# A change to a kernel

A Trainium2 kernel in Tile. Each change is traced through the code before it is run; then its result is given, and at the end why.

## The inputs

From the reference program:

~~~python
kernel_name = 'mk_seq_preln_d1_jaxref_r4_7d0c1f'
~~~

The reference program's inputs, by name, type and shape:

~~~text
L0_attn_dense: float32 [4, 1024, 256]
L0_attn_adj_rows: int32 [32768]
L0_attn_adj_cols: int32 [32768]
L0_attn_adj_vals: float32 [32768]
L0_attn_wq: float32 [256, 64]
L0_attn_wk: float32 [256, 64]
L0_attn_wv_w: float32 [256, 256]
L0_attn_wv_b: float32 [256]
L0_attn_qkv_w: float32 [256, 1536]
L0_attn_out_w: float32 [512, 256]
L0_attn_out_b: float32 [256]
L0_attn_conv_w: float32 [8, 1, 33, 1]
L0_ffn_Wr: float32 [8, 256]
L0_ffn_W1: float32 [8, 1024, 256]
L0_ffn_W2: float32 [8, 256, 1024]
L0_ffn_W3: float32 [8, 1024, 256]
~~~

## The kernel

This version passes the check below. Parts that the changes do not touch are left out, as marked.

~~~python
from contextlib import ExitStack, nullcontext
import concourse.bass as bass
import concourse.tile as tile
from concourse import bass_isa, mybir
from concourse.masks import make_identity
from concourse._compat import with_exitstack
F32 = mybir.dt.float32
BF16 = mybir.dt.bfloat16
I32 = mybir.dt.int32
AF = mybir.ActivationFunctionType
ALU = mybir.AluOpType
AX = mybir.AxisListType
PSUM = bass.MemoryType.PSUM
DRAM = bass.MemoryType.DRAM
P = 128
B, N, D = 4, 1024, 256
NT = N // P
KD = D // P
H, DH, M = 8, 64, 64
NP = H // 2
GL = P // (N // M)
CK = 33
CW = P + CK - 1
E = 32768
EC = E // P
CC = 88
EG = 8
DQ = 64
PL = 2
REST = 8
KB = 22
NX, FF = 8, 1024
NF = FF // P
NR = NX - 1
REG = B * N
NS = B * N // P + NR
SP = 64
NQ = 13
TAIL = (34, 36)
ROWS = NR * REG + 8 * P
PINV = 6
EPS = 1e-5
# ... lines 43 to 63 left out
):
    nc = tc.nc
    mm = nc.tensor.matmul
    def pool(name, bufs=1, **kw):
        return tc.tile_pool(name=name, bufs=bufs, **kw)
    const = ctx.enter_context(pool("const"))
# ... lines 70 to 73 left out
    xa = const.tile([P, NT, B, D], F32, name="xa")
# ... lines 75 to 78 left out
    hw = heads.enter_context(pool("headsw", side="right"))
    eb = fresh.enter_context(pool("edgesin", side="right"))
    zero = eb.tile([P, N // 2], F32, name="zero")
    nc.gpsimd.memset(zero, 0.0)
    ident = const.tile([P, P], F32, name="ident")
    make_identity(nc, ident)
    eps = const.tile([P, 1], F32, name="eps")
    nc.gpsimd.memset(eps, EPS)
    ones = const.tile([P, P], F32, name="ones")
    nc.gpsimd.memset(ones, 1.0)
    iota_i = const.tile([P, P], I32, name="iota_i")
    nc.gpsimd.iota(iota_i, pattern=[[1, P]], base=0, channel_multiplier=0)
    iota = const.tile([P, P], F32, name="iota")
    nc.vector.tensor_copy(iota, iota_i)
    desc = const.tile([P, NX - 1], F32, name="desc")
    nc.vector.tensor_scalar(desc, iota[:, : NX - 1], -1.0, float(NX - 1), ALU.mult, ALU.add)
    identb = const.tile([P, P], BF16, name="identb")
    nc.vector.tensor_copy(identb, ident)
    def norm_stats(xt, t, what, bs):
        B = bs.stop - bs.start
        what += str(bs.start)
        mv = main.tile([P, B, 2], F32, tag="mv", name=f"mv{what}{t}", bufs=2)
        for b in range(B):
            st = main.tile([P, 6], F32, tag="st", name=f"st{what}{t}_{b}", bufs=4)
            nc.vector.bn_stats(st, xt[:, bs.start + b, :])
            nc.vector.bn_aggr(mv[:, b, :], st)
        rstd = main.tile([P, B], F32, tag="rstd", name=f"rstd{what}{t}")
        nmr = main.tile([P, B], F32, tag="nmr", name=f"nmr{what}{t}")
        std = main.tile([P, B], F32, tag="std", name=f"std{what}{t}", bufs=2)
# ... lines 108 to 111 left out
    def evac(i, dst, src, scale=None):
        if i % 2:
            if scale is None:
                nc.scalar.copy(dst, src)
            else:
                nc.scalar.activation(dst, src, AF.Copy, scale=scale)
        elif scale is None:
            nc.vector.tensor_copy(dst, src)
        else:
            nc.vector.tensor_scalar_mul(dst, src, scale)
    scattered = []
    xg = const.tile([P, NT, D], F32, name="xg")
    a_d = [dram.tile([N * N, 1], F32, name=f"a_d{i}") for i in range(PL)]
    k_d = dram.tile([N, DQ], F32, name="k_d")
    y_d = dram.tile([B * N, D], F32, name="y_d")
    meta_d = dram.tile([ROWS, 4], F32, name="meta_d")
    conv_d = dram.tile([H, P * (CW + 1)], F32, name="conv_d")
    edges_end = ctx.enter_context(ExitStack())
    ed = edges_end.enter_context(pool("edges"))
    row_lo = hw.tile([P, EC], BF16, name="row_lo")
    row_hi = hw.tile([P, EC], BF16, name="row_hi")
    last3 = hw.tile([P, 3, EC], BF16, name="last3")
    lastv = ed.tile([P, NT], F32, name="lastv")
    ar = ed.tile([P, NT], F32, name="ar")
    good = ed.tile([P, NT], F32, name="good")
    qn = ed.tile([P, NT, DQ], F32, name="qn")
    kn = ed.tile([P, NT, DQ], F32, name="kn")
    qkT = ed.tile([P, N], F32, name="qkT")
    keys = [ed.tile([P, EC], F32, name=f"key{i}") for i in range(3)]
    packed = [ed.tile([P, CC], F32, name=f"packed{i}") for i in range(3)]
    cell = ed.tile([P, CC], I32, name="cell")
    pval = ed.tile([P, CC], F32, name="pval")
    most = ed.tile([P, 1], F32, name="most")
    over = ed.tile([P, 1], I32, name="over")
    one_lo = ed.tile([P, CC // 2, 64, 2], BF16, name="one_lo")
    one_hi = ed.tile([P, 16, CC], BF16, name="one_hi")
    def split3(dst, src, tmp):
        for i in range(3):
            nc.vector.tensor_copy(dst(i), src)
            if i < 2:
                nc.vector.tensor_tensor(tmp, src, dst(i), ALU.subtract)
                src = tmp
    def edge_keys(et, rows_i, cols_i, vals, slot):
        def wide(name, dt=F32):
            return et.tile([P, EC], dt, name=name, bufs=1)
# ... lines 157 to 172 left out
        n = et.tile([P, 1], F32, name="n")
# ... lines 174 to 191 left out
        nc.vector.tensor_tensor(neg, neg, vals, ALU.mult)
        split3(lambda i: last3[:, i], neg, neg)
    def pick(keys, to):
        for key, s in zip(keys, to):
            nc.vector.max(s, key)
            nc.vector.match_replace(key, s, key, 0.0)
    def value(val, picked, b):
        _, b1, b2 = (s.bitcast(I32) for s in picked)
        nc.vector.tensor_scalar(b, b1, 0xFFFF, 16, ALU.bitwise_and, ALU.logical_shift_left)
        nc.vector.tensor_scalar(val.bitcast(I32), b2, 0xFFFF, None, ALU.bitwise_and)
        nc.vector.tensor_tensor(val.bitcast(I32), val.bitcast(I32), b, ALU.bitwise_or)
    def edge_pack(et, cs):
        w = cs.stop - cs.start
        b = et.tile([P, w], I32, tag="pb", name=f"pb{cs.start}", bufs=2)
        none = et.tile([P, w], F32, tag="none", name=f"none{cs.start}", bufs=2)
# ... lines 207 to 211 left out
        for i in range(cs.start, cs.stop):
# ... lines 213 to 218 left out
            if i and i % REST == 0:
                tc.add_manual_dep(
# ... lines 221 to 225 left out
    def edge_hots(et):
        lo, hi = et.tile([P, CC], BF16, name="lo5"), et.tile([P, CC], BF16, name="hi5")
        b = et.tile([P, CC], I32, name="hb")
        none = et.tile([P, CC], F32, name="hnone")
# ... lines 230 to 235 left out
        shape = [P, CC // 2, 64, 2]
# ... lines 237 to 240 left out
        shape = [P, 16, CC // 8, 8]
# ... lines 242 to 246 left out
    def edge_last(et, ps, gs):
        for g in gs:
            cs = slice(g * 16, g * 16 + 16)
            oh = et.tile([P, P, 16], BF16, tag="ohl", name=f"ohl{g}")
# ... lines 251 to 253 left out
            hi = et.tile([P, 16, NT], BF16, tag="hil", name=f"hil{g}")
            nc.vector.tensor_tensor(
                hi, row_hi[:, cs].unsqueeze(2).to_broadcast([P, 16, NT]),
                iotab.unsqueeze(1).to_broadcast([P, 16, NT]), ALU.is_equal,
            )
            rt = et.tile([P, 16, 3, NT], BF16, tag="rtl", name=f"rtl{g}")
            shape = [P, 16, 3, NT]
            nc.vector.tensor_tensor(
                rt, last3[:, :, cs].rearrange("p k i -> p i k").unsqueeze(3).to_broadcast(shape),
                hi.unsqueeze(2).to_broadcast(shape), ALU.mult,
            )
            pb = ps.tile([P, 512], F32, tag="ps", name=f"pl3_{g}")
            for i in range(16):
                mm(pb[:, 0 : 3 * NT], lhsT=oh[:, :, i],
                   rhs=rt[:, i].rearrange("p k h -> p (k h)"), start=(i == 0), stop=(i == 15))
            pbv = pb[:, 0 : 3 * NT].rearrange("p (k h) -> p h k", h=NT)
            if g:
                add = et.tile([P, NT], F32, tag="ladd", name=f"ladd{g}", bufs=2)
                nc.vector.tensor_reduce(add, pbv, AX.X, ALU.add)
                nc.vector.tensor_tensor(lastv, lastv, add, ALU.add)
            else:
                nc.vector.tensor_reduce(lastv, pbv, AX.X, ALU.add)
    def dot(sp, dst, g):
        m = sp.tile([P, NT, DQ], F32, tag="m", name="m", bufs=1)
        nc.vector.tensor_tensor(m, g, qn, ALU.mult)
        nc.vector.tensor_reduce(dst, m, AX.X, ALU.add)
    def direct(sp, keys, name, acc, first, last):
        def some(what, dt=F32):
            return sp.tile([P, EG], dt, tag="d" + what, name=f"d{what}{name}")
        picked = [some(f"p{i}") for i in range(3)]
        pick(keys, picked)
        b0 = picked[0].bitcast(I32)
        b, col, dv, lo, hi = some("b", I32), some("c", I32), some("v"), some("l"), some("h")
        nc.vector.tensor_scalar(col, b0, 10, N - 1, ALU.logical_shift_right, ALU.bitwise_and)
        kg = sp.tile([P, EG, DQ], F32, tag="kg", name=f"kg{name}", bufs=1)
        for i in range(EG):
            nc.gpsimd.indirect_dma_start(
                out=kg[:, i, :], out_offset=None, in_=k_d,
                in_offset=bass.IndirectOffsetOnAxis(ap=col[:, i : i + 1], axis=0),
            )
        value(dv, picked, b)
        nc.vector.tensor_scalar(b, b0, P - 1, None, ALU.bitwise_and)
        nc.vector.tensor_copy(lo, b)
        nc.vector.tensor_scalar(b, b0, 7, NT - 1, ALU.logical_shift_right, ALU.bitwise_and)
        nc.vector.tensor_copy(hi, b)
        oh = sp.tile([P, EG, P], F32, tag="oh", name=f"oh{name}", bufs=1)
        shape = [P, EG, P]
        nc.vector.tensor_tensor(
            oh, lo.unsqueeze(2).to_broadcast(shape), iota.unsqueeze(1).to_broadcast(shape),
            ALU.is_equal,
        )
        hv = sp.tile([P, EG, NT], F32, tag="hv", name=f"hv{name}")
        shape = [P, EG, NT]
        nc.vector.tensor_tensor(
            hv, hi.unsqueeze(2).to_broadcast(shape),
            iota[:, 0:NT].unsqueeze(1).to_broadcast(shape), ALU.is_equal,
        )
        nc.vector.tensor_tensor(hv, hv, dv.unsqueeze(2).to_broadcast(shape), ALU.mult)
        for i in range(EG):
            kv = sp.tile([P, NT, DQ], F32, tag="kv", name=f"kv{name}_{i}")
            shape = [P, NT, DQ]
            nc.vector.tensor_tensor(
                kv, hv[:, i, :].unsqueeze(2).to_broadcast(shape),
                kg[:, i, :].unsqueeze(1).to_broadcast(shape), ALU.mult,
            )
            mm(acc, lhsT=oh[:, i, :], rhs=kv,
               start=(first and i == 0), stop=(last and i == EG - 1))
    iotab = hw.tile([P, NT], BF16, name="iotab")
    nc.vector.tensor_copy(iotab, iota[:, 0:NT])
    iota_x = hw.tile([P, P, 16], BF16, name="iota_x")
    nc.vector.tensor_copy(iota_x, iota.unsqueeze(2).to_broadcast([P, P, 16]))
    alpha = const.tile([P, NT], F32, name="alpha")
    nalpha = const.tile([P, NT], F32, name="nalpha")
    val = [None] * NT
    def normed(enc, t):
        rstd, nmr = stats[t]
        for b in range(B):
            nc.scalar.activation(
                enc[:, b, :], x[t][:, b, :], AF.Identity, bias=nmr[:, b : b + 1],
                scale=rstd[:, b : b + 1],
            )
    def added(enc, t):
        nc.vector.tensor_tensor(
            enc, enc, xg[:, t, :].unsqueeze(1).to_broadcast([P, B, D]), ALU.add
        )
        nc.vector.scalar_tensor_tensor(x[t], enc, 2.0, x[t], ALU.mult, ALU.add)
    yT = [None] * NT
    def mixed(t, enc, tile_, ps, tag, beside=lambda: None):
        xt = x[t]
        sig, u, y = tile_("sig"), tile_("u"), tile_("enc")
        yt = late.tile([P, KD, B, P], F32, tag="T", name=f"yT{t}")
        yT[t] = yt
        halves = (slice(0, 2), slice(2, 4))
        for bs in halves:
            nc.scalar.activation(sig[:, bs], val[t][:, bs], AF.Sigmoid, scale=nalpha[:, t : t + 1])
            nc.vector.scalar_tensor_tensor(
                u[:, bs], val[t][:, bs], alpha[:, t : t + 1], enc[:, bs], ALU.mult, ALU.subtract
            )
            nc.scalar.activation(sig[:, bs], sig[:, bs], AF.Square)
        others = beside()
        for i, bs in enumerate(halves):
            nc.vector.tensor_tensor(u[:, bs], u[:, bs], sig[:, bs], ALU.mult)
            nc.vector.scalar_tensor_tensor(xt[:, bs], u[:, bs], 2.0, xt[:, bs], ALU.mult, ALU.add)
            rstd2, nmr2 = norm_stats(xt, t, "f", bs)
            for b in range(bs.start, bs.stop):
                j = b - bs.start
                nc.scalar.activation(
                    y[:, b, :], xt[:, b, :], AF.Identity, bias=nmr2[:, j : j + 1],
                    scale=rstd2[:, j : j + 1],
                )
            pt = ps.tile([P, KD, 2, P], F32, tag=tag, name=f"pty{t}_{i}")
            for k in range(KD):
                for b in range(2):
                    nc.tensor.transpose(
                        pt[:, k, b, :], y[:, bs.start + b, k * P : (k + 1) * P], ident
                    )
            evac(i, yt[:, :, bs, :], pt)
        nc.sync.dma_start(out=y_d.rearrange("(b t p) d -> p t b d", b=B, p=P)[:, t], in_=y)
        return others
    def turned(tt, xt, name, ps, tag, on=None):
        for k in range(KD):
            pt = ps.tile([P, B, P], F32, tag=tag, name=f"ptv{name}_{k}")
            for b in range(B):
                nc.tensor.transpose(pt[:, b, :], xt[:, b, k * P : (k + 1) * P], ident)
            evac(k if on is None else on, tt[:, k], pt)
        return tt
    def values(t, tt, ps, tag):
        vt = late.tile([P, B, D], F32, tag="T", name=f"val{t}")
        val[t] = vt
        pvs = []
        for b2 in range(2):
            pv = ps.tile([P, 2, D], F32, tag=tag, name=f"pval{t}_{b2}")
# ... lines 386 to 390 left out
        def bias():
            for b2 in range(2):
                nc.vector.tensor_tensor(
                    vt[:, 2 * b2 : 2 * b2 + 2, :], pvs[b2],
                    wvb.unsqueeze(1).to_broadcast([P, 2, D]), ALU.add
                )
        return bias
    with ExitStack() as at:
        wp = at.enter_context(pool("aw"))
        ps = at.enter_context(pool("aps", 4, space=PSUM))
# ... lines 401 to 404 left out
        rows_i = eb.tile([P, EC], I32, name="rows_i")
        cols_i = eb.tile([P, EC], I32, name="cols_i")
        vals = eb.tile([P, EC], F32, name="vals")
        for dst, src in ((rows_i, adj_rows), (cols_i, adj_cols), (vals, adj_vals)):
            nc.scalar.dma_start(out=dst, in_=src.rearrange("(p c) -> p c", c=EC))
        slot = eb.tile([P, EC], I32, name="slot")
        nc.gpsimd.iota(slot, pattern=[[-1, EC]], base=EC - 1 + 64, channel_multiplier=0)
        qkv_v = qkv_w.rearrange("(k p) f -> p k f", p=P)
        wqk8 = ap.tile([P, KD, 2 * H * DH], F32, name="wqk8", bufs=1)
# ... lines 414 to 421 left out
        wv8 = hw.tile([P, KD, H * DH], F32, name="wv8")
        nc.sync.dma_start(out=wv8, in_=qkv_v[:, :, 2 * H * DH :])
        d0T = wp.tile([P, KD, N], F32, name="d0T")
        band = wp.tile([P, H, CW], F32, name="band")
        wo = wp.tile([P, NP, D], F32, name="wo")
        nc.sync.dma_start(out=wo, in_=out_w.rearrange("(c p) d -> p c d", p=P))
        wqk = wp.tile([P, KD, P], F32, name="wqk")
        nc.sync.dma_start(out=wqk[:, :, 0:DQ], in_=wq.rearrange("(k p) d -> p k d", p=P))
        nc.sync.dma_start(out=wqk[:, :, DQ:], in_=wk.rearrange("(k p) d -> p k d", p=P))
        outb = wp.tile([P, D], F32, name="outb")
        nc.sync.dma_start(out=outb, in_=out_b.partition_broadcast(P))
        outbT = wp.tile([P, KD], F32, name="outbT")
        nc.sync.dma_start(out=outbT, in_=out_b.rearrange("(k p) -> p k", p=P))
        wv_sb = const.tile([P, KD, D], F32, name="wv_sb")
        nc.sync.dma_start(out=wv_sb, in_=wv_w.rearrange("(k p) d -> p k d", p=P))
        wvb = const.tile([P, D], F32, name="wvb")
        nc.sync.dma_start(out=wvb, in_=wv_b.partition_broadcast(P))
        wr_sb = const.tile([P, KD, NX], F32, name="wr_sb")
        nc.sync.dma_start(out=wr_sb, in_=wr_t.rearrange("(k p) e -> p k e", p=P))
        nc.sync.dma_start(
            out=conv_d.rearrange("h (p x) -> p h x", x=CW + 1),
            in_=zero[:, 0 : CW + 1].unsqueeze(1).to_broadcast([P, H, CW + 1]),
        )
        nc.sync.dma_start(
# ... lines 446 to 451 left out
        free = const.tile([P, ROWS // P // 8, 4], F32, name="free")
# ... lines 453 to 456 left out
        near = ap.tile([P, 4, 32], F32, name="near", bufs=1)
        nc.gpsimd.memset(near, 1.0)
        L = N // M
# ... lines 460 to 467 left out
        jbd = ap.tile([P, P], F32, name="jbd", bufs=1)
# ... lines 469 to 471 left out
        qbd = ap.tile([P, NP, B, P], F32, name="qbd", bufs=1)
        kbd = ap.tile([P, NP, P], F32, name="kbd", bufs=1)
        xbd = wp.tile([P, NP, P], F32, name="xbd")
        bbd = wp.tile([P, NP, P], F32, name="bbd")
# ... lines 476 to 478 left out
        for i in range(2):
            wt = ap.tile([P, NP, D], F32, name=f"wT{i}", bufs=1)
            wT.append(wt)
            for h2 in range(2):
                pt = ps.tile([P, 2, D], F32, tag="ps", name=f"ptw{i}_{h2}")
# ... lines 484 to 488 left out
        pool_x = psw.tile([P, B, D], F32, tag="wide", name="pool_x")
        pool_m = psz.tile([P, NP, P], F32, tag="pz", name="pool_m")[:, 0, 0:B]
        mva = ap.tile([P, B, NT, 2], F32, name="mva", bufs=1)
        rstda = const.tile([P, NT, B], F32, name="rstda")
        nmra = const.tile([P, NT, B], F32, name="nmra")
        stats = [(rstda[:, t], nmra[:, t]) for t in range(NT)]
        for b in range(B):
            for t in range(NT):
                st = main.tile([P, 6], F32, tag="st", name=f"sta{b}_{t}", bufs=4)
# ... lines 498 to 500 left out
            std = main.tile([P, NT], F32, tag="stda", name=f"stda{b}", bufs=2)
# ... lines 502 to 504 left out
            gw = ap.tile([P, 2, 4, 32], F32, tag="gw", name=f"gw{b}")
            shape = [P, 2, 4, 32]
            nc.gpsimd.tensor_tensor(
                gw, near.unsqueeze(1).to_broadcast(shape),
                rstd.rearrange("p (a i) -> p a i", i=4).unsqueeze(3).to_broadcast(shape), ALU.mult,
            )
            for t in range(NT):
                a, i = divmod(t, 4)
                mm(pool_x[32 * a : 32 * a + 32, b, :], lhsT=gw[:, a, i], rhs=x[t][:, b, :],
                   start=(i == 0 and b % 2 == 0), stop=(i == 3 and b % 2 == 1))
            for t in range(NT) if b == 0 else ():
                d0 = ap.tile([P, D], F32, tag="d0", name=f"d0_{t}")
# ... lines 517 to 519 left out
                pt = ps.tile([P, 512], F32, tag="ps", name=f"ptr{t}")[:, 0 : KD * P].rearrange(
# ... lines 521 to 529 left out
        mean_l = ap.tile([M, B], F32, name="mean_l", bufs=1)
        nc.vector.tensor_copy(mean_l, pool_m[0:M])
        pl_x = ap.tile([M, B, D], F32, name="pl_x", bufs=1)
        pT = ap.tile([P, KD, B, M], F32, name="pT", bufs=1)
        pt = ps.tile([P, KD, B, M], F32, tag="ps", name="ptl")
# ... lines 535 to 542 left out
        lane_i = wp.tile([P, 1], I32, name="lane_i")
        nc.gpsimd.iota(lane_i, pattern=[[1, 1]], base=0, channel_multiplier=1)
        low = const.tile([P, P], F32, name="low")
# ... lines 546 to 550 left out
        tok_i = const.tile([P, NT * B], I32, name="tok_i")
# ... lines 552 to 555 left out
        def picks(gs):
            for g in gs:
                pick(keys, [s[:, g * 8 : g * 8 + 8] for s in packed])
            edge_pack(ed, slice(gs.start * 8, gs.stop * 8))
        picks(range(0, 2))
        klt = ap.tile([P, NP, B, M], F32, name="klt", bufs=1)
        for c in range(NP):
            pl = ps.tile([P, 2, B * M], F32, tag="ps", name=f"pl{c}")
# ... lines 564 to 575 left out
        a2 = ap.tile([P, B * NP, M], F32, name="a2", bufs=1)
        rsum = wp.tile([P, B * NP], F32, name="rsum")
        for h2 in range(2):
            pa2 = ps.tile([P, 8, M], F32, tag="ps", name=f"pa2_{h2}")
# ... lines 580 to 582 left out
            mx = ap.tile([P, 8], F32, tag="mx", name=f"mx2_{h2}")
# ... lines 584 to 587 left out
            sm = ap.tile([P, 8], F32, tag="sm", name=f"sm2_{h2}")
# ... lines 589 to 595 left out
        pcs = psw.tile([P, 2, 512], F32, tag="wide", name="pcs")
# ... lines 597 to 600 left out
        rc = wp.tile([P, 2], F32, name="rc")
        nc.vector.tensor_reduce(rc[:, 0:1], rsum, AX.X, ALU.max)
        nc.vector.tensor_reduce(rc[:, 1:2], pcs, AX.XY, ALU.max)
        rcm = wp.tile([P, 2], F32, name="rcm")
        nc.gpsimd.partition_all_reduce(rcm, rc, P, bass_isa.ReduceOp.max)
        isc = wp.tile([P, 1], F32, name="isc")
        nc.vector.tensor_tensor(isc, rcm[:, 0:1], rcm[:, 1:2], ALU.mult)
        nc.vector.reciprocal(isc, isc)
        g1 = hw.tile([P, KD, H * M], F32, name="g1")
        g3 = hw.tile([P, KD, H * M], F32, name="g3")
        for k in range(KD):
            for dst, wt, l, scale in ((g3, wT[1], qbd[:, :, 0, :], None), (g1, wT[0], kbd, DH ** -0.5)):
                pg = ps.tile([P, NP, P], F32, tag="ps", name="pg_lm")
# ... lines 614 to 617 left out
        woT = ap.tile([P, KD, H * DH], F32, name="woT", bufs=1)
        for k in range(KD):
            pt = ps.tile([P, NP, P], F32, tag="ps", name=f"pto{k}")
# ... lines 621 to 623 left out
        wox = wp.tile([P, NP, P], F32, name="wox")
        pw = ps.tile([P, NP, P], F32, tag="ps", name="pwox")
# ... lines 626 to 630 left out
        pw = ps.tile([P, NP, P], F32, tag="ps", name="pbqk")
# ... lines 632 to 634 left out
        bqk = wp.tile([P, 1], F32, name="bqk")
# ... lines 636 to 638 left out
        a1T = ap.tile([P, NP, N], F32, name="a1T", bufs=1)
# ... lines 640 to 643 left out
        def zt(tag, name):
            return zp.tile([P, NP, P], F32, tag=tag, name=name, bufs=2 if tag in ("za", "zT") else 1)
        def prod(name, lhsT, rhs):
            pz = psz.tile([P, NP, P], F32, tag="pz", name=name)
            for c in range(NP):
                mm(pz[:, c, :], lhsT=lhsT[:, c, :], rhs=rhs[:, c, :], start=True, stop=True)
            return pz
        id13 = wp.tile([P, P], F32, name="id13")
        nc.vector.tensor_scalar(id13, ident, 13.0, None, ALU.mult)
        xT = zt("xT", "xT")
        pxt = psz.tile([P, NP, P], F32, tag="pz", name="pxt")
# ... lines 655 to 679 left out
        tok = const.tile([P, NT * B], F32, name="tok")
        own = const.tile([P, 1], F32, name="own")
        nc.vector.tensor_copy(tok, tok_i)
        nc.vector.tensor_copy(own, lane_i)
        paired = const.tile([P, 1], F32, name="paired")
        nc.vector.tensor_scalar(paired, own, float(2 * NQ), None, ALU.is_lt)
        inside = const.tile([P, 1], F32, name="inside")
        nc.vector.tensor_scalar(inside, paired, float(2 * NQ), float(-2 * NQ), ALU.mult, ALU.add)
        nc.vector.tensor_tensor(inside, inside, own, ALU.add)
        half_i = const.tile([P, 1], I32, name="half_i")
        nc.vector.tensor_scalar(half_i, lane_i, 1, None, ALU.arith_shift_right)
        which = const.tile([P, 1], F32, name="which")
# ... lines 692 to 694 left out
        spread = wp.tile([64, 2, P], F32, name="spread")
        nc.vector.memset(spread, 0.0)
        for h in range(2):
            nc.vector.tensor_scalar(
                spread[:, h, 64 * h : 64 * h + 64], ident[0:64, 0:64], -1.0, None, ALU.mult
            )
        nc.vector.tensor_scalar(lane_i, lane_i, 1, None, ALU.bitwise_and)
        lane = wp.tile([P, 1], F32, name="lane")
        nc.vector.tensor_copy(lane, lane_i)
        col2 = wp.tile([P, 2], F32, name="col2")
        nc.vector.tensor_scalar(col2, iota[:, 0:2], lane, None, ALU.is_equal)
        fan = wp.tile([P, 2, 64, 2], BF16, name="fan")
# ... lines 707 to 709 left out
        v = vp.tile([P, NT, H * DH], F32, name="v")
        for s in range(NT):
            pv = ps.tile([P, 512], F32, tag="ps", name=f"pv{s}")
# ... lines 713 to 717 left out
        def score(s):
            p1[s] = psz.tile([P, H, M], F32, tag="pz", name=f"p1_{s}")
            for k in range(KD):
                mm(p1[s].rearrange("p h m -> p (h m)"), lhsT=d0T[:, k, s * P : (s + 1) * P],
                   rhs=g1[:, k, :], start=(k == 0), stop=(k == KD - 1))
        def soft(s):
            mx = hp.tile([P, H], F32, tag="mx", name=f"mx1_{s}")
            nc.vector.tensor_reduce(mx, p1[s], AX.X, ALU.max, negate=True)
            a1 = hp.tile([P, H, M], F32, tag="a1", name=f"a1_{s}")
            sm = hp.tile([P, H], F32, tag="sm", name=f"sm1_{s}")
# ... lines 728 to 734 left out
            pt = ps.tile([P, NP, P], F32, tag="ps", name=f"pt1_{s}")
# ... lines 736 to 742 left out
        for c in range(NP):
            p3 = psw.tile([P, N], F32, tag="wide", name=f"p3_{c}")
# ... lines 745 to 749 left out
            mx3 = hp.tile([P, 1], F32, tag="mx3", name=f"mx3_{c}")
            nc.vector.tensor_reduce(mx3, p3, AX.X, ALU.max, negate=True)
            e3 = hp.tile([P, N], F32, tag="e3", name=f"e3_{c}", bufs=1)
            s3 = hp.tile([P, 1], F32, tag="s3", name=f"s3_{c}")
# ... lines 754 to 757 left out
            e3T = hp.tile([P, NT, P], F32, tag="e3T", name=f"e3T{c}", bufs=1)
            for n2 in range(2):
                pt = ps.tile([P, 4, P], F32, tag="ps", name=f"pt3_{c}_{n2}")
# ... lines 761 to 766 left out
            pb = ps.tile([P, P], F32, tag="ps", name=f"pb{c}")
# ... lines 768 to 784 left out
        for n2 in range(2):
            lo, hi = n2 * 512, n2 * 512 + 512
            for c in range(NP):
                po = ps.tile([P, 512], F32, tag="ps", name=f"po{c}_{n2}")
                mm(po, lhsT=zb[:, c, :], rhs=a1T[:, c, lo:hi], start=True, stop=False)
                for j in range(2):
                    h = 2 * c + j
                    reach = []
                    for s in range(NT):
                        o0 = s * P - CK // 2
                        a, b = max(o0, lo), min(o0 + CW, hi)
                        if a < b:
                            reach.append((s, a, b, a - o0))
                    for n, (s, a, b, j0) in enumerate(reach):
                        mm(po[64 * j : 64 * j + 64, a - lo : b - lo],
                           lhsT=v[:, s, h * DH : (h + 1) * DH], rhs=band[:, h, j0 : j0 + b - a],
                           start=False, stop=(n == len(reach) - 1))
                evac(1, a1T[:, c, lo:hi], po)
        conv.close()
        ep = at.enter_context(pool("edges2", 2))
        onesb = wp.tile([P, 1], BF16, name="onesb")
        nc.vector.memset(onesb, 1.0)
        cnt = psw.tile([P, 2, 512], F32, tag="wide", name="cnt")
        pce, pn = cnt[:, 0], cnt[:, 1]
        av = []
        def counted(cs):
            for c in cs:
                av.append(late.tile([P, N], F32, tag="T", name=f"av{c}"))
                for i in range(PL):
                    ac = cp.tile([P, N], F32, tag="ac", name=f"ac{c}_{i}") if i else av[c]
                    nc.sync.dma_start(out=ac, in_=a_v[i][:, c])
                    nz = cp.tile([P, NT, P], BF16, tag="nz", name=f"nz{c}_{i}", bufs=3)
# ... lines 817 to 824 left out
        for n2 in range(2):
            cs = slice(n2 * 512, n2 * 512 + 512)
            pq = ps.tile([P, 512], F32, tag="ps", name=f"pqk{n2}")
# ... lines 828 to 833 left out
        for n2 in range(2):
            ts = slice(n2 * 4, n2 * 4 + 4)
            pt = ps.tile([P, 4, P], F32, tag="ps", name=f"ptq{n2}")
# ... lines 837 to 845 left out
        edges = wp.tile([64, NT, 2], F32, name="edges")
        nc.scalar.copy(edges.rearrange("p t h -> p (t h)"), pce[0:64, 0:16])
        pe = ps.tile([P, 512], F32, tag="ps", name="pe")
        for h in range(2):
            mm(pe[:, 0:NT], lhsT=spread[:, h, :], rhs=edges[:, :, h], start=(h == 0), stop=(h == 1))
        less = wp.tile([P, NT], F32, name="less")
# ... lines 852 to 855 left out
        bad = wp.tile([P, NT], BF16, name="bad")
        nc.vector.tensor_scalar(bad, less, -0.5, None, ALU.is_lt)
        nc.vector.tensor_scalar(good, less, -0.5, None, ALU.is_gt)
        lo_t = ep.tile([P, CC // 2, P], BF16, name="lo_t", bufs=1)
        for g in range(0, CC // 2, 8):
            n = min(8, CC // 2 - g)
            pt = ps.tile([P, 8, P], BF16, tag="ps", name=f"plo{g}")
# ... lines 863 to 867 left out
        ptab = ps.tile([P, 512], F32, tag="ps", name="ptab")[:, 0:16].rearrange(
# ... lines 869 to 873 left out
        table = ep.tile([P, 2, 16], BF16, name="table", bufs=1)
# ... lines 875 to 878 left out
        hit = ep.tile([P, CC], F32, name="hit", bufs=1)
        for g in range(0, CC, 32):
            n = min(32, CC - g)
            pk = ps.tile([P, 32, 16], F32, tag="ps", name=f"pk{g}")
# ... lines 883 to 886 left out
            hx = ep.tile([P, 32, 16], F32, tag="hx", name=f"hx{g}")
# ... lines 888 to 892 left out
        nbad = wp.tile([P, 1], F32, name="nbad")
        nc.vector.tensor_reduce(nbad, hit, AX.X, ALU.add)
        worst = wp.tile([P, 1], F32, name="worst")
# ... lines 896 to 898 left out
        taken = ep.tile([P, CC], I32, name="taken", bufs=1)
# ... lines 900 to 903 left out
        gq = ep.tile([DQ, N], F32, name="gq", bufs=1)
        pg = [ps.tile([P, 512], F32, tag="ps", name=f"pg{n2}") for n2 in range(2)]
        for c in range(NT):
            for n2 in range(2):
                mm(pg[n2][0:DQ, :], lhsT=kn[:, c, :], rhs=av[c][:, n2 * 512 : n2 * 512 + 512],
                   start=(c == 0), stop=(c == NT - 1))
        for n2 in range(2):
            cs = slice(n2 * 512, n2 * 512 + 512)
            nc.vector.scalar_tensor_tensor(
                gq[:, cs], pg[n2][0:DQ, :], 0.125, qkT[0:DQ, cs], ALU.mult, ALU.mult
            )
        pa = ps.tile([P, 512], F32, tag="ps", name="par")
        for t in range(NT):
            mm(pa[:, t : t + 1], lhsT=gq[:, t * P : (t + 1) * P], rhs=ones[0:DQ, 0:1],
               start=(t == 0), stop=(t == NT - 1))
        nc.vector.tensor_tensor(ar, pa[:, 0:NT], good, ALU.mult)
        beyond = nc.values_load(over[0:1, 0:1], min_val=0, max_val=EC)
        lastk = ep.tile([P, P], F32, name="lastk", bufs=1)
        nc.vector.tensor_copy(lastk, ident[:, P - 1 : P].to_broadcast([P, P]))
        pk = ps.tile([P, 512], F32, tag="ps", name="pkl")
        mm(pk[:, 0:DQ], lhsT=lastk, rhs=kn[:, NT - 1, :], start=True, stop=True)
        term = ed.tile([P, NT], F32, name="term")
        dot(ep, term, pk[:, 0:DQ].unsqueeze(1).to_broadcast([P, NT, DQ]))
        nc.vector.tensor_tensor(lastv, lastv, term, ALU.mult)
        pgb = psz.tile([P, NT, DQ], F32, tag="pz", name="pg_bad")
        direct(ep, packed, "", pgb, True, True)
        nc.vector.tensor_tensor(ar, ar, lastv, ALU.add)
        term = ed.tile([P, NT], F32, name="term2")
        dot(ep, term, pgb)
        nc.vector.tensor_tensor(ar, ar, term, ALU.add)
        enc0 = late.tile([P, B, D], F32, tag="T", name="enc0")
        normed(enc0, 0)
        tt0 = late.tile([P, KD, B, P], F32, tag="T", name="tt0")
        turned(tt0, enc0, "e0", ps, "ps", 1)
        add_bias = values(0, tt0, ps, "ps")
        def attended(ts):
            px = ps.tile([P, 2, D], F32, tag="ps", name=f"px{ts[0]}")
            for i, t in enumerate(ts):
                for c in range(NP):
                    mm(px[:, i, :], lhsT=a1T[:, c, t * P : (t + 1) * P], rhs=wo[:, c, :],
                       start=(c == 0), stop=(c == NP - 1))
            return px, ts
        def biased(px, ts):
            n = len(ts)
            nc.vector.tensor_tensor(
                xg[:, ts[0] : ts[0] + n, :], px[:, 0:n, :],
                outb.unsqueeze(1).to_broadcast([P, n, D]), ALU.add
            )
        first = attended([0])
        with tc.If(beyond > 0):
            pg = psz.tile([P, NT, DQ], F32, tag="pz", name="pg_more")
# ... lines 955 to 959 left out
        am = ed.tile([P, 1], F32, name="am")
        nc.vector.tensor_reduce(am, ar, AX.X, ALU.max)
        amx = ed.tile([P, 1], F32, name="amx")
        nc.gpsimd.partition_all_reduce(amx, am, P, bass_isa.ReduceOp.max)
        nc.vector.tensor_scalar_mul(amx, amx, -1.0)
        asum = ed.tile([P, 1], F32, name="asum")
        nc.scalar.activation(alpha, ar, AF.Exp, bias=amx, accum_out=asum)
        table = ed.tile([P, 1], F32, name="sigmoid")
        nc.scalar.activation(table, asum, AF.Sigmoid)
        pt = ps.tile([P, 512], F32, tag="ps", name="ptot")
        mm(pt[:, 0:1], lhsT=ones, rhs=asum, start=True, stop=True)
        rtot = ed.tile([P, 1], F32, name="rtot")
# ... lines 972 to 977 left out
        some = mixed(0, enc0, lambda what: late.tile([P, B, D], F32, tag="T", name=what + "0"),
# ... lines 979 to 986 left out
    pm = ctx.enter_context(pool("pm", 2, space=PSUM))
    latest = [None]
    def load_expert(e, name):
        return load_up(e, name) + (load_down(e, name),)
    def load_up(e, name):
        w1 = wpool.tile([P, KD, FF], F32, tag="w1", name=f"w1_{name}")
        w3 = wpool.tile([P, KD, FF], F32, tag="w3", name=f"w3_{name}")
        for dst, src in ((w1, w1_t), (w3, w3_t)):
            latest[0] = nc.sync.dma_start(
                out=dst, in_=src[e, :, :].rearrange("o (k p) f -> p (o k) f", p=P)
            ).ins
        return w1, w3
    def load_down(e, name):
        w2 = wpool.tile([P, NF, D], F32, tag="w2", name=f"w2_{name}")
        latest[0] = nc.sync.dma_start(
            out=w2, in_=w2_t[e, :, :].rearrange("o (f p) d -> p (o f) d", p=P)
        ).ins
        return w2
    e_d = dram.tile([B * N, D], F32, name="e_d")
    start = rc_.tile([P, NR], F32, name="start")
# ... lines 1007 to 1010 left out
    tp = ctx.enter_context(pool("t"))
    gates = [None] * NT
    run = [start]
    def place(t, sel, gate):
        seen = tp.tile([P, B + 1, NR], F32, tag="seen", name=f"seen{t}", bufs=2)
        pt = pm.tile([P, 512], F32, tag="pm", name=f"ppl{t}")
# ... lines 1017 to 1020 left out
        before = pt[:, 0:w].rearrange("p (b e) -> p b e", b=B)
# ... lines 1022 to 1025 left out
        nxt = main.tile([P, NR], F32, tag="run", name=f"run{t}", bufs=2)
        nc.vector.tensor_copy(nxt, seen[:, B, :])
        run.append(nxt)
        at = tp.tile([P, B, NR], F32, tag="at", name=f"at{t}", bufs=2)
        nc.vector.tensor_tensor(at, before, seen[:, 0:B, :], ALU.add)
        nc.vector.tensor_tensor(at, at, sel, ALU.mult)
        pf = tp.tile([P, B], F32, tag="pf", name=f"pf{t}", bufs=2)
        nc.vector.tensor_reduce(pf, at, AX.X, ALU.add)
        pos = tp.tile([P, B], I32, tag="pos", name=f"pos{t}", bufs=2)
        nc.vector.tensor_copy(pos, pf)
        info = tp.tile([P, B, 4], F32, tag="info", name=f"info{t}", bufs=2)
# ... lines 1037 to 1046 left out
    def prologue(t):
        if t:
            def tile_(what):
                return tp.tile([P, B, D], F32, tag=what, name=f"{what}{t}", bufs=2)
            enc = tile_("enc")
            normed(enc, t)
            tt = tp.tile([P, KD, B, P], F32, tag="tt", name=f"tv{t}", bufs=1)
            values(t, turned(tt, enc, t, pm, "pm"), pm, "pm")()
            added(enc, t)
            mixed(t, enc, tile_, pm, "pm")
        yt = yT[t]
        plg = pm.tile([P, 512], F32, tag="pm", name=f"plg{t}")[:, 0 : B * NX].rearrange(
            "p (b e) -> p b e", b=B
        )
        for b in range(B):
            for k in range(KD):
                mm(plg[:, b, :], lhsT=yt[:, k, b, :], rhs=wr_sb[:, k, :],
                   start=(k == 0), stop=(k == KD - 1))
        def small(name, w):
            return tp.tile([P, B, w], F32, tag=name, name=f"{name}{t}")
        def bc(a, w):
            return a.to_broadcast([P, B, w])
# ... lines 1069 to 1086 left out
        g = main.tile([P, B, 1], F32, tag="gates", name=f"gates{t}")
# ... lines 1088 to 1090 left out
    def slots():
        def row(name, w=NR, dt=F32):
            return rc_.tile([P, w], dt, name=name)
        def before(name, count):
            upto, b = row(name + "i"), row(name + "o")
            nc.vector.tensor_tensor_scan(upto, ones[:, 0:NR], count, 0.0, ALU.mult, ALU.add)
            nc.vector.tensor_tensor(b, upto, count, ALU.subtract)
            return upto, b
        n, ni, ns, two, nq = row("n"), row("ni", NR, I32), row("ns"), row("two", NR, I32), row("nq")
# ... lines 1100 to 1130 left out
        mg = rc_.tile([SP, P, 4], F32, name="mg")
# ... lines 1132 to 1136 left out
        gs = rc_.tile([P, NS - 2 * NQ, NR], F32, name="gs")
        es = row("es", NS - NQ)
        for lo, w, st in ((0, NQ, qo), (NQ, NS - 2 * NQ, ro)):
# ... lines 1140 to 1149 left out
        pt = pm.tile([P, 512], F32, tag="pm", name="pmg")
        for w in range(3):
            nc.tensor.transpose(pt[:, w * SP : (w + 1) * SP], mg[:, :, w], ident[0:SP, 0:SP])
        ids = rc_.tile([P, 2, SP], I32, name="ids")
# ... lines 1154 to 1157 left out
    def up(t, hs, fs):
        w1, w3, _ = w_all
        rhs = yT[t].rearrange("p k b n -> p k (b n)")
        for f in fs:
            pa = ph.tile([P, 512], F32, tag="ph", name=f"pa{t}_{f}")
            pb = ph.tile([P, 512], F32, tag="ph", name=f"pb{t}_{f}")
# ... lines 1164 to 1167 left out
            sa = tp.tile([P, 512], F32, tag="sa", name=f"sa{t}_{f}", bufs=3)
            nc.scalar.activation(sa, pa, AF.Silu)
            ht = hpool.tile([P, 512], F32, tag="h", name=f"h{t}_{f}", bufs=12)
            nc.vector.tensor_tensor(ht, sa, pb, ALU.mult)
            hs.append(ht)
    def down(t, hs, w2):
        for b in range(B):
            po = po_.tile([P, D], F32, tag="po", name=f"po{t}_{b}")
            for f in range(NF):
                mm(po, lhsT=hs[f][:, b * P : (b + 1) * P], rhs=w2[:, f, :],
                   start=(f == 0), stop=(f == NF - 1))
            nc.vector.scalar_tensor_tensor(
                x[t][:, b, :], po, gates[t][:, b, :], x[t][:, b, :], ALU.mult, ALU.add
            )
    def keep(t):
        nc.sync.dma_start(out=e_d.rearrange("(b t p) d -> p t b d", b=B, p=P)[:, t], in_=x[t])
    def slot_expert(s):
        u = s if s < NQ else s - NQ
        with tc.issue_after(latest[0]) if latest[0] is not None else nullcontext():
            return bass.ds(nc.sync.value_load(tab[0:1, u : u + 1], min_val=1, max_val=NR), 1)
    def slot_rows(s, what, src):
        ys = tp.tile([P, D], F32, tag=what, name=f"{what}{s}", bufs=4)
        nc.gpsimd.indirect_dma_start(
            out=ys, out_offset=None, in_=src,
            in_offset=bass.IndirectOffsetOnAxis(ap=ids[:, 0, s : s + 1], axis=0),
        )
        return ys
    def slot_in(s, ys):
        pt = pm.tile([P, KD, P], F32, tag="pm", name=f"pys{s}")
        for k in range(KD):
            nc.tensor.transpose(pt[:, k, :], ys[:, k * P : (k + 1) * P], ident)
        yst = tp.tile([P, KD, P], F32, tag="yst", name=f"yst{s}", bufs=2)
        evac(s, yst, pt)
        return yst
    def slot_up(s, w, yst, half):
        w1, w3 = w
        fs = slice(half * 512, half * 512 + 512)
        pa = ph.tile([P, 512], F32, tag="ph", name=f"sa{s}_{half}")
        pb = ph.tile([P, 512], F32, tag="ph", name=f"sb{s}_{half}")
# ... lines 1207 to 1209 left out
        sa = tp.tile([P, 512], F32, tag="sa", name=f"ssa{s}_{half}", bufs=3)
        nc.scalar.activation(sa, pa, AF.Silu)
        h = hpool.tile([P, 512], F32, tag="h", name=f"sh{s}_{half}", bufs=12)
        nc.vector.tensor_tensor(h, sa, pb, ALU.mult)
        return h
    def slot_turn(s, h, half):
        pt = pm.tile([P, 512], F32, tag="pm", name=f"pht{s}_{half}")
        for i in range(4):
            nc.tensor.transpose(pt[:, i * P : (i + 1) * P], h[:, i * P : (i + 1) * P], ident)
        ht = hpool.tile([P, 512], F32, tag="h", name=f"sht{s}_{half}", bufs=12)
        evac(half, ht, pt)
        return ht
    def slot_down(s, w2, hts):
        po = po_.tile([P, D], F32, tag="po", name=f"spo{s}")
        for f in range(NF):
            i = f % 4
            mm(po, lhsT=hts[f // 4][:, i * P : (i + 1) * P], rhs=w2[:, f, :],
               start=(f == 0), stop=(f == NF - 1))
        slot_out(s, po)
    def slot_out(s, po):
        ot = tp.tile([P, D], F32, tag="ot", name=f"ot{s}", bufs=2)
        nc.vector.scalar_tensor_tensor(
            ot, po, gate[:, s : s + 1], sofar.pop(s), ALU.mult, ALU.add
        )
        nc.gpsimd.indirect_dma_start(
            out=out_rows, out_offset=bass.IndirectOffsetOnAxis(ap=ids[:, 1, s : s + 1], axis=0),
            in_=ot, in_offset=None, bounds_check=B * N - 1, oob_is_err=False,
        )
    def pair_in(u, ys):
        pt = pm.tile([P, KD, 2, P], F32, tag="pm", name=f"pyp{u}")
        for k in range(KD):
            for i in range(2):
                nc.tensor.transpose(pt[:, k, i, :], ys[i][:, k * P : (k + 1) * P], ident)
        yst = tp.tile([P, KD, 2, P], F32, tag="yst", name=f"ypt{u}", bufs=2)
        evac(u, yst, pt)
        return yst
    def pair_up(u, w, yst, js):
        hs = []
        for j in js:
            pa = ph.tile([P, 2, 2 * P], F32, tag="ph", name=f"qa{u}_{j}")
            pb = ph.tile([P, 2, 2 * P], F32, tag="ph", name=f"qb{u}_{j}")
# ... lines 1251 to 1257 left out
            sa = tp.tile([P, 2, 2 * P], F32, tag="sa", name=f"qs{u}_{j}", bufs=3)
            nc.scalar.activation(sa, pa, AF.Silu)
            h = hpool.tile([P, 2, 2 * P], F32, tag="h", name=f"qh{u}_{j}", bufs=12)
# ... lines 1261 to 1263 left out
    def pair_down(u, w2, hs):
        for i in range(2):
            po = po_.tile([P, D], F32, tag="po", name=f"qo{u}_{i}")
            for f in range(NF):
                mm(po, lhsT=hs[f // 2][:, f % 2, i * P : (i + 1) * P], rhs=w2[:, f, :],
                   start=(f == 0), stop=(f == NF - 1))
            slot_out(2 * u + i, po)
# ... lines 1271 to 1292 left out
    def ready(s):
        who = slot_expert(s)
        if s not in rows:
            rows[s] = slot_rows(s, "ys", y_d)
        w13[s] = load_up(who, f"s{s}")
        w2s[s] = load_down(who, f"s{s}")
        return slot_in(s, rows.pop(s)), who
# ... lines 1300 to 1355 left out
    for i, lo in enumerate(TAIL):
# ... lines 1357 to 1361 left out
def kernel(**inputs):
# ... lines 1363 to 1366 left out
    at, ff = "L0_attn_", "L0_ffn_"
# ... lines 1368 to 1387 left out
    for name, v in given.items():
        v = np.ascontiguousarray(v)
        arrays[f"in_{name}"] = v
        args.append(nc.dram_tensor(f"in_{name}", v.shape, mybir.dt.from_np(v.dtype), kind="ExternalInput").ap())
    args.append(nc.dram_tensor("out_0", (B, N, D), F32, kind="ExternalOutput").ap())
# ... lines 1393 to 1397 left out
~~~

## The check

Each version is built for the chip and then run in the instruction-level simulator with its race detector on. The run must end, and the outputs must be finite and agree with the reference within bounds. A version can fail by a data race, a semaphore race, a deadlock, NaN or inf, wrong values, a read of memory that it has not written, or a refusal by the build. The simulator fills memory that was never written with NaN and refuses most reads of bytes that still belong to an earlier tile. Tile gives a tile its slot at its first write; tiles of one tag take their slots in the order in which the code first writes them, while other ready work may be reordered; a deadlock over slots is found when the kernel is built.

## Change 1, to the kernel above

~~~diff
--- before.py
+++ after.py
@@ -130,7 +130,8 @@
     ed = edges_end.enter_context(pool("edges"))
     row_lo = hw.tile([P, EC], BF16, name="row_lo")
     row_hi = hw.tile([P, EC], BF16, name="row_hi")
-    last3 = hw.tile([P, 3, EC], BF16, name="last3")
+    last3 = hw.tile([P, 4, EC], BF16, name="last3")
+    lasts = ed.tile([P, P], F32, name="lasts")
     lastv = ed.tile([P, NT], F32, name="lastv")
     ar = ed.tile([P, NT], F32, name="ar")
     good = ed.tile([P, NT], F32, name="good")
@@ -191,6 +192,7 @@
             nc.vector.tensor_tensor(key.bitcast(I32), what, mask, ALU.bitwise_and)
         nc.vector.tensor_tensor(neg, neg, vals, ALU.mult)
         split3(lambda i: last3[:, i], neg, neg)
+        nc.vector.memset(last3[:, 3], 0.0)
     def pick(keys, to):
         for key, s in zip(keys, to):
             nc.vector.max(s, key)
@@ -256,23 +258,21 @@
                 hi, row_hi[:, cs].unsqueeze(2).to_broadcast([P, 16, NT]),
                 iotab.unsqueeze(1).to_broadcast([P, 16, NT]), ALU.is_equal,
             )
-            rt = et.tile([P, 16, 3, NT], BF16, tag="rtl", name=f"rtl{g}")
-            shape = [P, 16, 3, NT]
+            rt = et.tile([P, 16, 4, NT], BF16, tag="rtl", name=f"rtl{g}")
+            shape = [P, 16, 4, NT]
             nc.vector.tensor_tensor(
                 rt, last3[:, :, cs].rearrange("p k i -> p i k").unsqueeze(3).to_broadcast(shape),
                 hi.unsqueeze(2).to_broadcast(shape), ALU.mult,
             )
             pb = ps.tile([P, 512], F32, tag="ps", name=f"pl3_{g}")
             for i in range(16):
-                mm(pb[:, 0 : 3 * NT], lhsT=oh[:, :, i],
-                   rhs=rt[:, i].rearrange("p k h -> p (k h)"), start=(i == 0), stop=(i == 15))
-            pbv = pb[:, 0 : 3 * NT].rearrange("p (k h) -> p h k", h=NT)
+                q = 32 * (i % 4)
+                mm(pb[q : q + 32, 0:P], lhsT=rt[:, i].rearrange("p k h -> p (k h)"),
+                   rhs=oh[:, :, i], start=(i < 4), stop=(i >= 12))
             if g:
-                add = et.tile([P, NT], F32, tag="ladd", name=f"ladd{g}", bufs=2)
-                nc.vector.tensor_reduce(add, pbv, AX.X, ALU.add)
-                nc.vector.tensor_tensor(lastv, lastv, add, ALU.add)
+                nc.vector.tensor_tensor(lasts, lasts, pb[:, 0:P], ALU.add)
             else:
-                nc.vector.tensor_reduce(lastv, pbv, AX.X, ALU.add)
+                nc.vector.tensor_copy(lasts, pb[:, 0:P])
     def dot(sp, dst, g):
         m = sp.tile([P, NT, DQ], F32, tag="m", name="m", bufs=1)
         nc.vector.tensor_tensor(m, g, qn, ALU.mult)
@@ -436,8 +436,9 @@
         nc.sync.dma_start(out=wv_sb, in_=wv_w.rearrange("(k p) d -> p k d", p=P))
         wvb = const.tile([P, D], F32, name="wvb")
         nc.sync.dma_start(out=wvb, in_=wv_b.partition_broadcast(P))
-        wr_sb = const.tile([P, KD, NX], F32, name="wr_sb")
-        nc.sync.dma_start(out=wr_sb, in_=wr_t.rearrange("(k p) e -> p k e", p=P))
+        wr_sb = const.tile([P, KD, 32], F32, name="wr_sb")
+        nc.vector.memset(wr_sb, 0.0)
+        nc.sync.dma_start(out=wr_sb[:, :, 0:NX], in_=wr_t.rearrange("(k p) e -> p k e", p=P))
         nc.sync.dma_start(
             out=conv_d.rearrange("h (p x) -> p h x", x=CW + 1),
             in_=zero[:, 0 : CW + 1].unsqueeze(1).to_broadcast([P, H, CW + 1]),
@@ -508,8 +509,8 @@
                 gw, near.unsqueeze(1).to_broadcast(shape),
                 rstd.rearrange("p (a i) -> p a i", i=4).unsqueeze(3).to_broadcast(shape), ALU.mult,
             )
-            for t in range(NT):
-                a, i = divmod(t, 4)
+            for i, a in ((i, a) for i in range(4) for a in range(2)):
+                t = 4 * a + i
                 mm(pool_x[32 * a : 32 * a + 32, b, :], lhsT=gw[:, a, i], rhs=x[t][:, b, :],
                    start=(i == 0 and b % 2 == 0), stop=(i == 3 and b % 2 == 1))
             for t in range(NT) if b == 0 else ():
@@ -787,15 +788,15 @@
             for c in range(NP):
                 po = ps.tile([P, 512], F32, tag="ps", name=f"po{c}_{n2}")
                 mm(po, lhsT=zb[:, c, :], rhs=a1T[:, c, lo:hi], start=True, stop=False)
-                for j in range(2):
-                    h = 2 * c + j
-                    reach = []
-                    for s in range(NT):
-                        o0 = s * P - CK // 2
-                        a, b = max(o0, lo), min(o0 + CW, hi)
-                        if a < b:
-                            reach.append((s, a, b, a - o0))
-                    for n, (s, a, b, j0) in enumerate(reach):
+                reach = []
+                for s in range(NT):
+                    o0 = s * P - CK // 2
+                    a, b = max(o0, lo), min(o0 + CW, hi)
+                    if a < b:
+                        reach.append((s, a, b, a - o0))
+                for n, (s, a, b, j0) in enumerate(reach):
+                    for j in range(2):
+                        h = 2 * c + j
                         mm(po[64 * j : 64 * j + 64, a - lo : b - lo],
                            lhsT=v[:, s, h * DH : (h + 1) * DH], rhs=band[:, h, j0 : j0 + b - a],
                            start=False, stop=(n == len(reach) - 1))
@@ -901,20 +902,21 @@
         for s3 in packed:
             b = s3.bitcast(I32)
             nc.vector.tensor_tensor(b, b, taken, ALU.bitwise_and)
-        gq = ep.tile([DQ, N], F32, name="gq", bufs=1)
-        pg = [ps.tile([P, 512], F32, tag="ps", name=f"pg{n2}") for n2 in range(2)]
+        gq = ep.tile([P, 512], F32, name="gq", bufs=1)
+        pg = ps.tile([P, 512], F32, tag="ps", name="pg")
         for c in range(NT):
             for n2 in range(2):
-                mm(pg[n2][0:DQ, :], lhsT=kn[:, c, :], rhs=av[c][:, n2 * 512 : n2 * 512 + 512],
-                   start=(c == 0), stop=(c == NT - 1))
+                mm(pg[64 * n2 : 64 * n2 + 64, :], lhsT=kn[:, c, :],
+                   rhs=av[c][:, n2 * 512 : n2 * 512 + 512], start=(c == 0), stop=(c == NT - 1))
         for n2 in range(2):
-            cs = slice(n2 * 512, n2 * 512 + 512)
+            r = slice(64 * n2, 64 * n2 + 64)
             nc.vector.scalar_tensor_tensor(
-                gq[:, cs], pg[n2][0:DQ, :], 0.125, qkT[0:DQ, cs], ALU.mult, ALU.mult
+                gq[r, :], pg[r, :], 0.125, qkT[0:DQ, n2 * 512 : n2 * 512 + 512], ALU.mult, ALU.mult
             )
         pa = ps.tile([P, 512], F32, tag="ps", name="par")
         for t in range(NT):
-            mm(pa[:, t : t + 1], lhsT=gq[:, t * P : (t + 1) * P], rhs=ones[0:DQ, 0:1],
+            r = slice(64 * (t // 4), 64 * (t // 4) + 64)
+            mm(pa[:, t : t + 1], lhsT=gq[r, t % 4 * P : t % 4 * P + P], rhs=ones[r, 0:1],
                start=(t == 0), stop=(t == NT - 1))
         nc.vector.tensor_tensor(ar, pa[:, 0:NT], good, ALU.mult)
         beyond = nc.values_load(over[0:1, 0:1], min_val=0, max_val=EC)
@@ -924,6 +926,11 @@
         mm(pk[:, 0:DQ], lhsT=lastk, rhs=kn[:, NT - 1, :], start=True, stop=True)
         term = ed.tile([P, NT], F32, name="term")
         dot(ep, term, pk[:, 0:DQ].unsqueeze(1).to_broadcast([P, NT, DQ]))
+        pt = ps.tile([P, 512], F32, tag="ps", name="plt")
+        nc.tensor.transpose(pt[:, 0:P], lasts, ident)
+        nc.vector.tensor_reduce(
+            lastv, pt[:, 0:P].rearrange("p (q h) -> p h q", h=NT), AX.X, ALU.add
+        )
         nc.vector.tensor_tensor(lastv, lastv, term, ALU.mult)
         pgb = psz.tile([P, NT, DQ], F32, tag="pz", name="pg_bad")
         direct(ep, packed, "", pgb, True, True)
@@ -1055,13 +1062,15 @@
             added(enc, t)
             mixed(t, enc, tile_, pm, "pm")
         yt = yT[t]
-        plg = pm.tile([P, 512], F32, tag="pm", name=f"plg{t}")[:, 0 : B * NX].rearrange(
-            "p (b e) -> p b e", b=B
-        )
-        for b in range(B):
-            for k in range(KD):
-                mm(plg[:, b, :], lhsT=yt[:, k, b, :], rhs=wr_sb[:, k, :],
+        pl = pm.tile([P, 512], F32, tag="pm", name=f"plt{t}")
+        for k in range(KD):
+            for b in range(B):
+                mm(pl[32 * b : 32 * b + 32, 0:P], lhsT=wr_sb[:, k, :], rhs=yt[:, k, b, :],
                    start=(k == 0), stop=(k == KD - 1))
+        lg = tp.tile([P, P], F32, tag="lg", name=f"lg{t}", bufs=1)
+        nc.scalar.copy(lg, pl[:, 0:P])
+        nc.tensor.transpose(pl[:, P : 2 * P], lg, ident)
+        plg = pl[:, P : 2 * P].rearrange("p (b e) -> p b e", b=B)[:, :, 0:NX]
         def small(name, w):
             return tp.tile([P, B, w], F32, tag=name, name=f"{name}{t}")
         def bc(a, w):
~~~

### Trace

1. The hunks in order.
- `last3` grows to [P,4,EC] bf16; new `lasts` [P,P] f32 in `ed`.
- `memset(last3[:, 3], 0.0)` after `split3`.
- `edge_last`: `rt` gets 4 planes; operands swapped; output `pb[q:q+32, 0:P]`; sums go into `lasts`.
- `wr_sb` becomes [P,KD,32], zeroed, DMA into `[:, :, 0:NX]`.
- `pool_x` matmuls reordered, `i` outer, `a` inner.
- `po` matmuls reordered, `j` innermost.
- `gq` becomes [P,512]; one `pg` bank in two partition halves; `pa` operands start at partition 0 or 64.
- New `plt` transpose of `lasts`, reduce into `lastv`.
- `prologue`: logits into quadrants of `pl`, copy to `lg`, transpose into `pl[:, P:2P]`.

2. `last3`. Is plane 3 written before `rt` reads it? `split3` writes planes 0 to 2 and the memset writes plane 3, in `edge_keys`, which already fed `edge_last`. Tile orders the read after both.

3. `edge_last` matmuls. `lhsT` is [128, 4*8=32], `rhs=oh[:, :, i]` is [128,128], the output is 32 partitions by 128 columns.
- i=0: q=0, start. i=1: q=32, start. i=3: q=96, start. i=4: q=0, adds. i=15: q=96, stop.
- Do the four starts clear each other? The Trainium skill, "PSUM — Partial Sum Buffer", says a first matmul clears bits only over its bank and the quadrants it writes. Four quadrants are four independent groups.
- All 128 partitions of `pb[:, 0:P]` are written before the copy at g=0. Later groups add one SBUF input at partition 0 and one PSUM input. The calls to `edge_last` are left out.

4. `plt`. `lasts[32q+8k+h, m]` holds the partial sum for quadrant q, plane k, tile h, row m. After the transpose, column = 8*(4q+k)+h. `"p (q h) -> p h q", h=NT` reduces over 16 entries: 4 quadrants by 4 planes, plane 3 being zero. That equals the old sum over i and k, so `lastv` is now first written here, just before `lastv * term` reads it. Other uses of `lastv` in the lines left out cannot be seen. `pk` is released by `dot`, so the extra "ps" tile finds a slot among 4.

5. `wr_sb`. The memset covers all 32 columns and the DMA overwrites 0:8. Tile tracks this write-after-write pair, so the DMA's columns 0:8 are kept; columns 8:32, which only the memset writes, stay zero.

6. `pool_x`. For b=0 the order is (i0,a0) start, (i0,a1) start, (i1,a0) and so on to (i3,a1). a=0 writes partitions 0:32 and a=1 writes 32:64, so neither start touches the other's bits. For b=1, columns 256:512 of the same bank have clear bits from b=0's start, so the first write overwrites and the rest add. b=2 starts bank 1. The sums are unchanged.

7. `po`. The opening matmul with `start=True` covers 128 partitions by 512 columns and sets every bit. All later ones have `start=False` and add. For n2=0, `reach` runs s=0 (columns 0:144) to s=4 (496:512). The j=0 stop arrives one matmul before the j=1 stop, on partitions 0:64 against 64:128. Per element the order of additions is as before.

8. `pg`. At c=0, n2=0 starts quadrants 0 and 1, and n2=1 starts quadrants 2 and 3. c=7 stops both. `kn` and `av` start at partition 0, so both are column tiles of one row tile, which may share a bank. Each half sums 8 terms.

9. `gq`. For n2=0 all operands sit on 0:64. For n2=1 the output `gq[64:128]` and `pg[64:128]` start at 64, while `qkT[0:DQ, 512:1024]` starts at 0. Is that refused or a hang? The Trainium skill, "VectorE: DVE Perf Modes", says the back end compares the start partitions of the SBUF inputs, and the hang needs two SBUF tensor inputs in different quadrants. Here `pg` is in PSUM, 0.125 is an immediate, and `qkT` is the only SBUF input. Neither condition is met. Whether the builder demands more, the Trainium skill does not say. The product pairs `pg[64+d, n]` with `qkT[d, 512+n]`, the same pair as before.

10. `pa`, values first.
- t=0: `gq[0:64, 0:128]`, `ones[0:64]`, column 0, start.
- t=3: `gq[0:64, 384:512]`, column 3.
- t=4: `gq[64:128, 0:128]`, `ones[64:128]`, column 4, which is old columns 512:640.
- t=7: `gq[64:128, 384:512]`, column 7, stop.
- The start at t=0 clears the bits of all four quadrants, and later columns overwrite. The indices are right.

11. `pa`, ordering. The row position of a matmul follows the start partition of `lhsT` and `rhs`. t=0 to 3 use rows 0:64 and t=4 to 7 use rows 64:128, so these are two row tiles. Before the change all eight used `gq[:, ...]` and `ones[0:DQ]` at partition 0, one row tile. Both tiles now write the single tile `par`: one bank, all 128 partitions, hence the same four quadrants.
- Does anything separate t=3 from t=4? They are neighbours on the TensorE queue. They write disjoint columns, and t=4 does not read anything t=3 makes.
- t=4 waits for the VectorE write of `gq[64:128]`. That write reads `pg` and `qkT` only and does not depend on any `pa` matmul, so it gives no order from t=3.
- Matmuls start and end in program order, but those on different row groups overlap in time. The Trainium skill, "PSUM — Partial Sum Buffer", says different row tiles cannot use one bank at the same time and software must synchronise them. It records an error at 4 or more columns and silently wrong sums at 1 or 2.
- Tile gives two TensorE instructions queue order only, which does not suffice across row tiles. No printed line adds a wait or gives the second row tile its own PSUM tile. This is an unordered bank conflict between t=3 and t=4.

12. `prologue`. `lhsT=wr_sb[:, k, :]` is [128,32] and `rhs` is [128,128]. k=0 starts quadrants 0 to 3 for b=0 to 3, and k=1 stops them. `lg` copies all 128 written partitions. The transpose writes `pl[:, 128:256]` after the copy, since it reads `lg`. It is a single write with no accumulation after it. Column 32b+e holds expert e of batch b, so `[:, :, 0:NX]` matches the old `plg`. Its readers are left out.

13. Space. `last3` gains 512 bytes, `lasts` 512, `rt` 256 per buffer, `wr_sb` 192, `lg` 512, and `gq` loses 2048. The pool lifetimes are partly left out, so no total can be formed. PSUM use drops by one live "ps" tile at `pg`.

14. Weighing. The rewritten sums in steps 3 to 10 and 12 trace to the old values, and every new read has a writer. A refusal of the shifted operands in step 9 or of the quadrant outputs is possible and would come first, but no stated rule demands it. The row-tile pair in step 11 is unordered on every schedule and stands in printed lines. The forecast is a PSUM bank conflict on `par` between the t=3 and t=4 matmuls.

Verdict before the run: it fails with a data race (chance of passing: 27 in 100).

### Result

The version failed with a data race.

~~~text
PsumBankConflict: PSUM bank conflict (core 0): PE WRITE(par_2628) and the earlier PE WRITE(par_2628) both use PSUM bank 0, partitions 0-31, and nothing orders them: the earlier instruction is PE instruction #1650 and engine PE is only synchronized with PE instructions through #1646. PSUM collision: two Tensor Engine matmuls from different row tiles (stationary operands at SBUF partitions 0 and 64, tiling mode 64x128) write the same PSUM bank quadrant (partitions 0-127 and 0-127) without ordering. The PE array runs different row tiles of one tiling mode concurrently; on trn2 this is NRT error 1004 (PSUM_COLLISION) at 4 or more fp32 columns per matmul and silently wrong sums at 1-2 columns.
Prior Instruction I-2632 :  PE Matmult out=[dt.float32@par_2628_set+3:[[512, 128], [1, 1]]] in=[dt.float32@ones_83_set:[[128, 64], [1, 1]], dt.float32@gq_2608_set+384:[[512, 64], [1, 128]]] start_tensor_calc=False stop_tensor_calc=False tile_size=(64, 128) tile_position=(0, 0) 
Current Instruction I-2633 :  PE Matmult wait:S[DVE_49]>=456 out=[dt.float32@par_2628_set+4:[[512, 128], [1, 1]]] in=[dt.float32@ones_83_set+8192:[[128, 64], [1, 1]], dt.float32@gq_2608_set+32768:[[512, 64], [1, 128]]] start_tensor_calc=False stop_tensor_calc=False tile_size=(64, 128) tile_position=(64, 0) 
~~~

## Trying a fix

Step 11 found it. I-2632, column +3 at `gq+384`, is t=3; I-2633, column +4 at `gq+32768` (row 64), is t=4. #1650 is past #1646, and both write `par_2628`. Each row tile needs its own PSUM tile; no other printed hunk mixes row tiles.

~~~diff
--- before.py
+++ after.py
@@ -914,10 +914,12 @@
                 gq[r, :], pg[r, :], 0.125, qkT[0:DQ, n2 * 512 : n2 * 512 + 512], ALU.mult, ALU.mult
             )
-        pa = ps.tile([P, 512], F32, tag="ps", name="par")
+        pa = [ps.tile([P, 512], F32, tag="ps", name=f"par{n2}") for n2 in range(2)]
         for t in range(NT):
             r = slice(64 * (t // 4), 64 * (t // 4) + 64)
-            mm(pa[:, t : t + 1], lhsT=gq[r, t % 4 * P : t % 4 * P + P], rhs=ones[r, 0:1],
-               start=(t == 0), stop=(t == NT - 1))
-        nc.vector.tensor_tensor(ar, pa[:, 0:NT], good, ALU.mult)
+            mm(pa[t // 4][:, t % 4 : t % 4 + 1], lhsT=gq[r, t % 4 * P : t % 4 * P + P],
+               rhs=ones[r, 0:1], start=(t % 4 == 0), stop=(t % 4 == 3))
+        for n2 in range(2):
+            cs = slice(4 * n2, 4 * n2 + 4)
+            nc.vector.tensor_tensor(ar[:, cs], pa[n2][:, 0:4], good[:, cs], ALU.mult)
         beyond = nc.values_load(over[0:1, 0:1], min_val=0, max_val=EC)
         lastk = ep.tile([P, P], F32, name="lastk", bufs=1)
~~~

Two live tiles never share a bank, so rows 0:64 and 64:128 now write apart. Each half opens its own group at column 0, and two multiplies fill all 8 columns of `ar`. With `pg`, both halves and `pkl` the "ps" count is 4, the pool's size; `plt` then takes a released slot. The remaining risk is a later fault that the stop hid, in `plt` or the router's logits, whose readers are left out; their printed arithmetic holds. Chance of passing: 83 in 100.

The patched version passed the check.

The run confirms that separate banks for the two row tiles end the conflict, and the outputs agree with the reference within bounds; the patched version was not run on a chip. The patch cures the fault: each row tile writes its own bank, so no wait between the tiles is needed. It gives up the one-bank `par` and the "ps" tile saved at `pg`, and takes two multiplies for one. No other hunk was tested alone.

## Why change 1 failed

The rule is stated by the message and by the Trainium skill, "PSUM — Partial Sum Buffer": different row tiles must not use one bank at the same time, and software must order them. Before the change, all eight matmuls took `gq` and `ones[0:DQ, 0:1]` from partition 0, so they were one row tile and queue order sufficed. A chip would be harmed if the two overlap: the page records silently wrong sums at one column (not run on a chip).

The trace in hindsight. The forecast was right, and by the real cause. Step 11 decided it.

The doubt of steps 9 and 14 is settled: the build accepted `gq[r, :]` at partition 64 beside `qkT[0:DQ, ...]`, and the quadrant outputs. The patched version differs from the failing one only in the `par` tiles, their matmuls and the multiply into `ar`, so the outputs bear out steps 2 to 9 and 12 together in the simulator; on a chip they are not run. Steps 2, 3, 4, 12 and 13 rested partly on left-out lines.

To carry over. When matmuls take `lhsT` and `rhs` from different start partitions, so that they are different row tiles of one tiling mode, check whether any two of them write the same PSUM bank and quadrant with only queue order between them. Disjoint columns and TensorE queue order do not separate row tiles; a PSUM tile for each row tile, or a wait that orders the two, does.
